# Moving the top-k scratch to another PSUM bank, reordering the first two batches, and giving the value projection one PSUM bank per head tile

A Trainium2 kernel in raw Bass, reviewed for correctness before it was run.

## The reference

~~~python
import numpy as np
import jax
import jax.numpy as jnp
def _softmax(x, axis=-1):
    return jax.nn.softmax(x, axis=axis)
def _gelu(x):
    return jax.nn.gelu(x, approximate=True)
def _silu(x):
    return jax.nn.silu(x)
def _sigmoid(x):
    return jax.nn.sigmoid(x)
def _layernorm(x, axis=-1, eps=1e-05):
    m = jnp.mean(x, axis=axis, keepdims=True)
    v = jnp.var(x, axis=axis, keepdims=True)
    return (x - m) / jnp.sqrt(v + eps)
def _scatter_add(tgt, idx, src, axis=0):
    return tgt.at[idx].add(src)
def _segment_sum(src, seg, n):
    return jax.ops.segment_sum(src, seg, n)
kernel_name = 'mk_xattn_seq_d1_seqx_r2_07db13'
def setup_inputs(seed: int=0):
    np.random.seed(seed)
    _w = jnp.asarray
    def _rec_inputs():
        import jax
        import jax.numpy as jnp
        _rk = jax.random.key(seed)
        x = -7.109e-05 + 0.9999 * jax.random.normal(jax.random.fold_in(_rk, 1), (8, 224, 512), jnp.float32)
        _lenS = 224 - jax.random.randint(jax.random.fold_in(_rk, 7), (8,), 0, max(1, 224 // 4) + 1, jnp.int32)
        _lenS2 = 750 - jax.random.randint(jax.random.fold_in(_rk, 8), (8,), 0, max(1, 750 // 4) + 1, jnp.int32)
        _ctx_1024P = jax.random.normal(jax.random.fold_in(_rk, 11), (8, 16, 512), jnp.float32)
        _ctx_1024c = jax.random.dirichlet(jax.random.fold_in(_rk, 511), 0.3 * jnp.ones((16,), jnp.float32), (8, 750))
        _ctx_1024t = jnp.einsum('bsk,bkd->bsd', _ctx_1024c, _ctx_1024P)
        _ctx_1024t = _ctx_1024t * jax.lax.rsqrt(jnp.mean(jnp.square(_ctx_1024t)) + 1e-12) * 0.953939
        ctx_1024 = -5.72187e-05 + 0.999849 * (_ctx_1024t + 0.3 * jax.random.normal(jax.random.fold_in(_rk, 611), (8, 750, 512), jnp.float32))
        return (x, ctx_1024)
    x, ctx_1024 = _rec_inputs()
    def _L0_xattn_setup():
        import jax, jax.numpy as jnp
        import numpy as np
        TOPK = 10
        NUM_HEADS = 16
        key = jax.random.key(seed)
        ks = jax.random.split(key, 8)
        B, N, S, D = (32, 1024, 1024, 512)
        sc = 1.0 / np.sqrt(D)
        return {'base_hidden': jax.random.normal(ks[0], (B, N, D), jnp.float32), 'scaffold_hidden': jax.random.normal(ks[1], (B, S, D), jnp.float32), 'in_proj_w': jax.random.normal(ks[2], (3 * D, D), jnp.float32) * sc, 'in_proj_b': jax.random.normal(ks[3], (3 * D,), jnp.float32) * 0.02, 'out_w': jax.random.normal(ks[4], (D, D), jnp.float32) * sc, 'out_b': jax.random.normal(ks[5], (D,), jnp.float32) * 0.02, 'score_w': jax.random.normal(ks[6], (1, D), jnp.float32) * sc, 'score_b': jax.random.normal(ks[7], (1,), jnp.float32) * 0.02}
    _L0_xattn_all = _L0_xattn_setup()
    _L0_xattn_in = {k: v for k, v in _L0_xattn_all.items() if k in ('in_proj_w', 'in_proj_b', 'out_w', 'out_b', 'score_w', 'score_b')}
    del _L0_xattn_all
    return {'x': x, 'ctx_1024': ctx_1024, 'L0_xattn_in_proj_w': _L0_xattn_in['in_proj_w'], 'L0_xattn_in_proj_b': _L0_xattn_in['in_proj_b'], 'L0_xattn_out_w': _L0_xattn_in['out_w'], 'L0_xattn_out_b': _L0_xattn_in['out_b'], 'L0_xattn_score_w': _L0_xattn_in['score_w'], 'L0_xattn_score_b': _L0_xattn_in['score_b']}
def reference(x, ctx_1024, L0_xattn_in_proj_w, L0_xattn_in_proj_b, L0_xattn_out_w, L0_xattn_out_b, L0_xattn_score_w, L0_xattn_score_b):
    import jax
    import jax.numpy as jnp
    def _L0_xattn_ref(base_hidden, scaffold_hidden, in_proj_w, in_proj_b, out_w, out_b, score_w, score_b):
        import jax, jax.numpy as jnp
        import numpy as np
        TOPK = 10
        NUM_HEADS = 16
        B, N, D = base_hidden.shape
        H = NUM_HEADS
        dh = D // H
        scores = jnp.einsum('bnd,d->bn', base_hidden, score_w[0]) + score_b[0]
        _, topk_idx = jax.lax.top_k(scores, TOPK)
        sparse_hidden = jnp.take_along_axis(base_hidden, topk_idx[:, :, None], axis=1)
        Wq, Wk, Wv = jnp.split(in_proj_w, 3, axis=0)
        bq, bk, bv = jnp.split(in_proj_b, 3)
        q = (sparse_hidden @ Wq.T + bq).reshape(B, TOPK, H, dh).transpose(0, 2, 1, 3)
        k = (scaffold_hidden @ Wk.T + bk).reshape(B, -1, H, dh).transpose(0, 2, 1, 3)
        v = (scaffold_hidden @ Wv.T + bv).reshape(B, -1, H, dh).transpose(0, 2, 1, 3)
        scale = 1.0 / np.sqrt(dh).astype(np.float32)
        logits = jnp.einsum('bhqd,bhkd->bhqk', q, k) * scale
        attn = jax.nn.softmax(logits, axis=-1)
        o = jnp.einsum('bhqk,bhkd->bhqd', attn, v).transpose(0, 2, 1, 3).reshape(B, TOPK, D)
        attn_out = o @ out_w.T + out_b
        return base_hidden.at[jnp.arange(B)[:, None], topk_idx].set(attn_out)
    x = _L0_xattn_ref(x, ctx_1024, L0_xattn_in_proj_w, L0_xattn_in_proj_b, L0_xattn_out_w, L0_xattn_out_b, L0_xattn_score_w, L0_xattn_score_b)
    return x
_drawn_inputs = setup_inputs
def setup_inputs(seed=0):
    import zlib
    import numpy as np
    out = dict(_drawn_inputs(seed))
    spreads = {}
    factors = {'L0_xattn_in_proj_b': 8.0, 'L0_xattn_out_b': 8.0}
    for name, (base, spread) in spreads.items():
        noise = np.random.default_rng([zlib.crc32(name.encode()), seed]).standard_normal(out[name].shape)
        drawn = base * np.exp(spread * noise) if base else spread * noise
        out[name] = jnp.asarray(drawn.astype(out[name].dtype))
    for name, factor in factors.items():
        out[name] = (out[name] * factor).astype(out[name].dtype)
    return out
~~~

## The kernel before

This version passed the check below.

~~~python
from contextlib import ExitStack
import concourse.bass as bass
from concourse import mybir
F32 = mybir.dt.float32
I32 = mybir.dt.int32
U32 = mybir.dt.uint32
ALU = mybir.AluOpType
ACT = mybir.ActivationFunctionType
AX = mybir.AxisListType
RMAX = bass.bass_isa.ReduceOp.max
B, N, D, S = 8, 224, 512, 750
HEADS, TOPK = 16, 10
DH = D // HEADS
P = 128
DT = D // P
HPT = P // DH
S_T = 6
S_P = S // S_T
BANK_T = S_T // 2
X_P = N // 2
HQ = HEADS * TOPK
GROUPS = [(0, 2), (2, B)]
GB = max(b1 - b0 for b0, b1 in GROUPS)
BQ = B * TOPK
SCALE = float(DH) ** -0.5
LOWEST = -3.4028234663852886e38
QK_STEPS = DT + 1
QK_UNITS = 2 * QK_STEPS
WARM_SCORES, WARM_CHOICE, WARM_GATHER = 11, 13, 16
CTX_MAIN = 120
def build(nc, x, ctx_rows, ctx_cols, wq, wk, wv, wo, in_bias, out_b, score_w, score_b, out):
    x_rows = x.rearrange("b n d -> (b n) d")
    out_rows = out.rearrange("b n d -> (b n) d")
    x_pairs = x.rearrange("b (p j) d -> p b j d", j=2)
    out_pairs = out.rearrange("b (p j) d -> p b j d", j=2)
    stack = ExitStack()
    with stack:
        def sb(name, shape, dt=F32):
            return stack.enter_context(nc.sbuf_tensor(name, shape, dt))
        def ps(name, shape):
            return stack.enter_context(nc.psum_tensor(name, shape, F32))
        def sem(name):
            return stack.enter_context(nc.semaphore(name))
        x_sb = sb("x_sb", [X_P, B, 2, D])
        wq_sb = sb("wq_sb", [P, DT, D])
        wk_sb = sb("wk_sb", [P, DT, D])
        wv_sb = sb("wv_sb", [P, DT, D])
        wo_sb = sb("wo_sb", [P, DT, D])
        bias_sb = sb("bias_sb", [P, 3, DT])
        out_b_sb = sb("out_b_sb", [BQ, D])
        score_w_sb = sb("score_w_sb", [X_P, D])
        score_b_sb = sb("score_b_sb", [GB, 1])
        ctx_c = [sb(f"ctx_c{n}", [P, DT, S_T, S_P]) for n in range(2)]
        ctx_r = [sb(f"ctx_r{n}", [S_P, S_T, D]) for n in range(2)]
        ident = sb("ident", [P, P])
        ones = sb("ones", [P, P])
        own_batch = sb("own_batch", [GB, GB, TOPK])
        row_base_i = sb("row_base_i", [GB, len(GROUPS)], I32)
        row_base = sb("row_base", [GB, len(GROUPS)])
        products = [sb(f"product{j}", [X_P, D]) for j in range(2)]
        scores = sb("scores", [X_P, 2, B])
        score_rows = sb("score_rows", [GB, N])
        score_rest = sb("score_rest", [GB, N])
        top = sb("top", [GB, 16])
        top_idx = sb("top_idx", [GB, 16], U32)
        idx_diag = sb("idx_diag", [GB, len(GROUPS), BQ])
        row_idx = [sb(f"row_idx{g}", [b1 * TOPK, 1], U32) for g, (b0, b1) in enumerate(GROUPS)]
        picked = [sb(f"picked{g}", [b1 * TOPK, D]) for g, (b0, b1) in enumerate(GROUPS)]
        picked_T = [sb(f"picked_T{g}", [P, DT, b1 * TOPK]) for g, (b0, b1) in enumerate(GROUPS)]
        key_bias = sb("key_bias", [P, DT, P])
        q_diag = [sb(f"q_diag{g}", [P, DT, b1 - b0, HPT, TOPK])
                  for g, (b0, b1) in enumerate(GROUPS)]
        qk = sb("qk", [P, B, QK_STEPS, HQ])
        col_max = sb("col_max", [S_P, HQ])
        all_max = sb("all_max", [S_P, HQ])
        shift = sb("shift", [S_P, HQ])
        probs = [sb(f"probs{n}", [S_P, S_T, HQ]) for n in range(2)]
        prob_sum = [sb(f"prob_sum{n}", [S_P, HQ]) for n in range(2)]
        inv_sum = sb("inv_sum", [P, HQ])
        mix = sb("mix", [P, DT, HEADS, BQ])
        o_T = sb("o_T", [P, DT, BQ])
        y_sb = sb("y_sb", [BQ, D])
        logits_ps = [ps(f"logits_ps{n}", [P, 2, 512]) for n in range(2)]
        mix_ps = [ps(f"mix_ps{n}", [P, 512]) for n in range(2)]
        misc_ps = [ps(f"misc_ps{n}", [P, 512]) for n in range(2)]
        fold_ps = mix_ps + misc_ps
        x_in = [sem(f"x_in{b}") for b in range(B)]
        score_w_in, score_b_in, bias_in, out_b_in = sem("score_w_in"), sem("score_b_in"), sem("bias_in"), sem("out_b_in")
        wq_in, wk_in, wv_in, wo_in = sem("wq_in"), sem("wk_in"), sem("wv_in"), sem("wo_in")
        ctx_c_in = [sem(f"ctx_c_in{n}") for n in range(2)]
        ctx_r_in = [sem(f"ctx_r_in{n}") for n in range(2)]
        consts_cleared, consts_done, vec_consts = sem("consts_cleared"), sem("consts_done"), sem("vec_consts")
        scored, scores_T, topk_step = sem("scored"), sem("scores_T"), sem("topk_step")
        idx_diag_done, idx_moved, idx_ready = sem("idx_diag_done"), sem("idx_moved"), sem("idx_ready")
        gathered = [sem(f"gathered{g}") for g in range(len(GROUPS))]
        picked_T_ps, picked_T_done = sem("picked_T_ps"), sem("picked_T_done")
        q_ps, q_done = sem("q_ps"), sem("q_done")
        qk_ps, qk_done = sem("qk_ps"), sem("qk_done")
        logits_done, max_done, max_step, shift_done = sem("logits_done"), sem("max_done"), sem("max_step"), sem("shift_done")
        shifted, exp_done, sum_done, den_done = sem("shifted"), sem("exp_done"), sem("sum_done"), sem("den_done")
        inv_done = sem("inv_done")
        mix_ready = [sem(f"mix_ready{n}") for n in range(2)]
        mix_out = [sem(f"mix_out{n}") for n in range(2)]
        o_ps, o_done, y_ps, y_done = sem("o_ps"), sem("o_done"), sem("y_ps"), sem("y_done")
        x_copied, scattered = sem("x_copied"), sem("scattered")
        block = stack.enter_context(nc.Block())
        @block.sync
        def _(sp):
            def load_cols(b, n):
                sp.dma_start(ctx_c[n][:, :, :, :], ctx_cols[b, :, :, :, :]).then_inc(ctx_c_in[n], 16)
            def load_rows(b, n):
                sp.dma_start(ctx_r[n][0:CTX_MAIN, :, :], ctx_rows[b, 0:CTX_MAIN, :, :]).then_inc(ctx_r_in[n], 16)
                sp.dma_start(ctx_r[n][CTX_MAIN:S_P, :, :], ctx_rows[b, CTX_MAIN:S_P, :, :]).then_inc(ctx_r_in[n], 16)
            def load_x(b0, b1):
                for b in range(b0, b1):
                    sp.dma_start(x_sb[:, b, :, :], x_pairs[:, b, :, :]).then_inc(x_in[b], 16)
            def copy_x(b):
                sp.dma_start(out_pairs[:, b, :, :], x_sb[:, b, :, :]).then_inc(x_copied, 16)
            load_x(*GROUPS[0])
            sp.dma_start(wq_sb[:, :, :], wq).then_inc(wq_in, 16)
            sp.dma_start(wk_sb[:, :, :], wk).then_inc(wk_in, 16)
            load_x(GROUPS[1][0], GROUPS[1][0] + 2)
            sp.wait_ge(gathered[0], 16)
            load_cols(0, 0)
            load_cols(1, 1)
            load_x(GROUPS[1][0] + 2, B)
            load_rows(0, 0)
            load_rows(1, 1)
            for b in range(B):
                sp.wait_ge(x_in[b], 16)
            with sp.Fori(0, B // 2 - 1) as i:
                for n in range(2):
                    b = i * 2 + (2 + n)
                    sp.wait_ge(logits_done, i * 2 + (1 + n))
                    load_cols(b, n)
                    sp.wait_ge(mix_ready[1], i * 2 + (1 + n))
                    load_rows(b, n)
                    copy_x(i * 2 + n)
            copy_x(B - 2)
            copy_x(B - 1)
            sp.dma_start(wv_sb[:, :, :], wv).then_inc(wv_in, 16)
            sp.dma_start(wo_sb[:, :, :], wo).then_inc(wo_in, 16)
            sp.wait_ge(scattered, 16)
        @block.gpsimd
        def _(pool):
            pool.memset(ident[:, :], 0.0).then_inc(consts_cleared, 1)
            pool.memset(own_batch[:, :, :], 0.0).then_inc(consts_cleared, 1)
            pool.memset(idx_diag[:, :, :], 0.0).then_inc(consts_done, 1)
            pool.wait_ge(consts_cleared, 2)
            pool.affine_select(out=ident[:, :], in_=ident[:, :], compare_op=ALU.not_equal, fill=1.0,
                               base=0, pattern=[[-1, P]], channel_multiplier=1).then_inc(consts_done, 1)
            pool.affine_select(out=own_batch[:, :, :], in_=own_batch[:, :, :], compare_op=ALU.not_equal, fill=1.0,
                               base=0, pattern=[[-1, GB], [0, TOPK]], channel_multiplier=1).then_inc(consts_done, 1)
            pool.iota(row_base_i[:, :], pattern=[[GROUPS[1][0] * N, len(GROUPS)]], base=0, channel_multiplier=N)\
                .then_inc(consts_done, 1)
            def gather(g):
                pool.wait_ge(idx_ready, g + 1)
                pool.indirect_dma_start(out=picked[g][:, :], out_offset=None, in_=x_rows,
                                        in_offset=bass.IndirectOffsetOnAxis(ap=row_idx[g][:, 0:1], axis=0))\
                    .then_inc(gathered[g], 16)
            gather(0)
            for b in range(B):
                if b in (GROUPS[0][0], GROUPS[1][0]):
                    pool.wait_ge(qk_done, QK_UNITS if b < GROUPS[1][0] else 2 * QK_UNITS)
                pool.wait_ge(max_done, b + 1)
                pool.wait_ge(shifted, b)
                pool.tensor_tensor(col_max[:, :], col_max[:, :], qk[0:S_P, b, DT, :], ALU.add).then_inc(max_step, 1)
                pool.wait_ge(max_step, b * 2 + 1)
                pool.partition_all_reduce(all_max[:, :], col_max[:, :], S_P, RMAX).then_inc(max_step, 1)
                pool.wait_ge(max_step, b * 2 + 2)
                pool.tensor_tensor(shift[:, :], qk[0:S_P, b, DT, :], all_max[:, :], ALU.subtract).then_inc(shift_done, 1)
                if b == 1:
                    gather(1)
            pool.wait_ge(x_copied, 16 * B)
            pool.wait_ge(y_done, 2)
            pool.indirect_dma_start(out=out_rows, out_offset=bass.IndirectOffsetOnAxis(ap=row_idx[1][:, 0:1], axis=0),
                                    in_=y_sb[:, :], in_offset=None).then_inc(scattered, 16)
        @block.scalar
        def _(act):
            act.dma_start(score_w_sb[:, :], score_w.broadcast_to([X_P, D])).then_inc(score_w_in, 16)
            act.dma_start(score_b_sb[:, :], score_b.broadcast_to([GB, 1])).then_inc(score_b_in, 16)
            act.dma_start(bias_sb[:, :, :], in_bias).then_inc(bias_in, 16)
            def copy_queries(g):
                b0, b1 = GROUPS[g]
                act.wait_ge(picked_T_ps, g + 1)
                nc.scalar.activation(picked_T[g][:, :, :], misc_ps[1][:, 0:DT * b1 * TOPK]
                                     .rearrange("p (t q) -> p t q", t=DT), ACT.Copy).then_inc(picked_T_done, 1)
                for u in range(QK_UNITS):
                    half, step = u // QK_STEPS, u % QK_STEPS
                    act.wait_ge(qk_ps, g * QK_UNITS + u + 1)
                    nc.scalar.activation(
                        qk[:, b0:b1, step, half * (HQ // 2):(half + 1) * (HQ // 2)].rearrange("p b (e c) -> p e b c", e=2),
                        fold_ps[u % 4][:, 0:HQ // 2 * (b1 - b0)].rearrange("p (e b c) -> p e b c", e=2, b=b1 - b0),
                        ACT.Copy).then_inc(qk_done, 1)
            def exponential(b, n):
                act.wait_ge(shifted, b + 1)
                nc.scalar.activation(probs[n][:, :, :], probs[n][:, :, :], ACT.Exp, scale=SCALE).then_inc(exp_done, 1)
            copy_queries(0)
            act.dma_start(out_b_sb[:, :], out_b.broadcast_to([BQ, D])).then_inc(out_b_in, 16)
            exponential(0, 0)
            exponential(1, 1)
            copy_queries(1)
            with act.Fori(1, B // 2) as i:
                exponential(i * 2, 0)
                exponential(i * 2 + 1, 1)
        @block.vector
        def _(dve):
            def score(b):
                dve.wait_ge(x_in[b], 16)
                for j in range(2):
                    if b:
                        dve.wait_ge(scored, 2 * b + j - 1)
                    nc.vector.tensor_tensor_reduce(
                        out=products[j][:, :], in0=x_sb[:, b, j, :], in1=score_w_sb[:, :], scale=1.0, scalar=0.0,
                        op0=ALU.mult, op1=ALU.add, accum_out=scores[:, j, b:b + 1]).then_inc(scored, 1)
            def choose(g):
                b0, b1 = GROUPS[g]
                nb = b1 - b0
                steps = [0]
                def link(ins):
                    steps[0] += 1
                    ins.then_inc(topk_step, 1)
                    dve.wait_ge(topk_step, 6 * g + steps[0])
                dve.wait_ge(scores_T, g + 1)
                link(nc.vector.tensor_scalar(
                    score_rows[0:nb, :].rearrange("b (p j) -> b j p", j=2),
                    logits_ps[0][0:nb, 0, 0:N].rearrange("b (j p) -> b j p", j=2), score_b_sb[0:nb, 0:1], None, ALU.add))
                link(nc.vector.max(top[0:nb, 0:8], score_rows[0:nb, :]))
                link(nc.vector.max_index(top_idx[0:nb, 0:8], top[0:nb, 0:8], score_rows[0:nb, :]))
                link(nc.vector.match_replace(score_rest[0:nb, :], top[0:nb, 0:8], score_rows[0:nb, :], LOWEST))
                link(nc.vector.max(top[0:nb, 8:16], score_rest[0:nb, :]))
                link(nc.vector.max_index(top_idx[0:nb, 8:16], top[0:nb, 8:16], score_rest[0:nb, :]))
                nc.vector.scalar_tensor_tensor(
                    out=idx_diag[0:nb, g, b0 * TOPK:b1 * TOPK].rearrange("p (b q) -> p b q", q=TOPK),
                    in0=top_idx[0:nb, 0:TOPK].unsqueeze(1).broadcast_to([nb, nb, TOPK]),
                    scalar=row_base[0:nb, g:g + 1], in1=own_batch[0:nb, 0:nb, :], op0=ALU.add, op1=ALU.mult)\
                    .then_inc(idx_diag_done, 1)
            def move_idx(g):
                dve.wait_ge(idx_moved, g + 1)
                nc.vector.tensor_copy(row_idx[g][:, :], logits_ps[0][0:GROUPS[g][1] * TOPK, 1, 0:1]).then_inc(idx_ready, 1)
            def spread_queries(g):
                b0, b1 = GROUPS[g]
                nb = b1 - b0
                for half in range(2):
                    dve.wait_ge(q_ps, 2 * g + half + 1)
                    for h in range(HPT):
                        rows = slice(h * DH, (h + 1) * DH)
                        last = nc.vector.tensor_tensor(
                            q_diag[g][rows, 2 * half:2 * half + 2, :, h, :],
                            misc_ps[half][rows, 0:2 * nb * TOPK].rearrange("p (t b q) -> p t b q", t=2, b=nb),
                            bias_sb[rows, 0, 2 * half:2 * half + 2].unsqueeze(2).unsqueeze(3)
                            .broadcast_to([DH, 2, nb, TOPK]), ALU.add)
                    last.then_inc(q_done, 1)
            def tiles(n):
                return logits_ps[n][0:S_P, :, 0:BANK_T * HQ].rearrange("p k (t c) -> p k t c", t=BANK_T)
            def find_max(b, n):
                dve.wait_ge(logits_done, b + 1)
                nc.vector.tensor_reduce(col_max[:, :], tiles(n).rearrange("p k t c -> p c k t"), AX.XY, ALU.max)\
                    .then_inc(max_done, 1)
            def subtract_max(b, n, waits_mix):
                dve.wait_ge(shift_done, b + 1)
                if waits_mix:
                    dve.wait_ge(mix_ready[1], b - 1)
                nc.vector.tensor_tensor(
                    probs[n][:, :, :].rearrange("p (k t) c -> p k t c", k=2), tiles(n),
                    shift[:, :].unsqueeze(1).unsqueeze(2).broadcast_to([S_P, 2, BANK_T, HQ]), ALU.add)\
                    .then_inc(shifted, 1)
            def sum_probs(b, n, waits_den):
                dve.wait_ge(exp_done, b + 1)
                if waits_den:
                    dve.wait_ge(den_done, b - 1)
                nc.vector.tensor_reduce(prob_sum[n][:, :], probs[n][:, :, :].rearrange("p t c -> p c t"), AX.X, ALU.add)\
                    .then_inc(sum_done, 1)
            def invert(b):
                dve.wait_ge(den_done, b + 1)
                if not isinstance(b, int) or b:
                    dve.wait_ge(mix_out[1], b)
                nc.vector.reciprocal(inv_sum[:, :], misc_ps[0][:, 0:HQ]).then_inc(inv_done, 1)
            def normalise(b, half):
                dve.wait_ge(inv_done, b + 1)
                dve.wait_ge(mix_ready[half], b + 1)
                nc.vector.tensor_tensor(
                    mix[:, 2 * half:2 * half + 2, :, bass.ds(b * TOPK, TOPK)],
                    mix_ps[half][:, 0:2 * HQ].rearrange("p (t h q) -> p t h q", t=2, h=HEADS),
                    inv_sum[:, :].rearrange("p (h q) -> p h q", h=HEADS).unsqueeze(1).broadcast_to([P, 2, HEADS, TOPK]),
                    ALU.mult).then_inc(mix_out[half], 1)
            def batch(b, n, waits=True):
                find_max(b, n)
                invert(b - 1)
                normalise(b - 1, 0)
                subtract_max(b, n, waits)
                normalise(b - 1, 1)
                sum_probs(b, n, waits)
            def finish_heads(k, c0, c1):
                dve.wait_ge(o_ps, k + 1)
                nc.vector.tensor_tensor(
                    o_T[:, :, c0:c1], misc_ps[1][:, 0:DT * (c1 - c0)].rearrange("p (t q) -> p t q", t=DT),
                    bias_sb[:, 2, :].unsqueeze(2).broadcast_to([P, DT, c1 - c0]), ALU.add).then_inc(o_done, 1)
            def finish_output():
                dve.wait_ge(out_b_in, 16)
                for half in range(2):
                    cols = slice(half * (D // 2), (half + 1) * (D // 2))
                    dve.wait_ge(y_ps, half + 1)
                    nc.vector.tensor_tensor(y_sb[:, cols], logits_ps[0][0:BQ, half, 0:D // 2], out_b_sb[:, cols],
                                            ALU.add).then_inc(y_done, 1)
            for g in range(len(GROUPS)):
                nc.vector.memset(q_diag[g][:, :, :, :, :], 0.0).then_inc(vec_consts, 1)
            nc.vector.memset(ones[:, :], 1.0).then_inc(vec_consts, 1)
            dve.wait_ge(consts_done, 4)
            nc.vector.tensor_copy(row_base[:, :], row_base_i[:, :]).then_inc(vec_consts, 1)
            dve.wait_ge(vec_consts, 4)
            dve.wait_ge(score_w_in, 16)
            score(0)
            score(1)
            dve.wait_ge(score_b_in, 16)
            choose(0)
            move_idx(0)
            dve.wait_ge(bias_in, 16)
            nc.vector.tensor_copy(key_bias[:, :, :], bias_sb[:, 1, :].unsqueeze(2).broadcast_to([P, DT, P]))\
                .then_inc(vec_consts, 1)
            spread_queries(0)
            score(2)
            score(3)
            score(4)
            score(5)
            find_max(0, 0)
            score(6)
            score(7)
            subtract_max(0, 0, False)
            find_max(1, 1)
            sum_probs(0, 0, False)
            choose(1)
            subtract_max(1, 1, False)
            move_idx(1)
            invert(0)
            normalise(0, 0)
            sum_probs(1, 1, False)
            normalise(0, 1)
            invert(1)
            normalise(1, 0)
            normalise(1, 1)
            spread_queries(1)
            find_max(2, 0)
            subtract_max(2, 0, True)
            sum_probs(2, 0, True)
            with dve.Fori(1, B // 2 - 1) as i:
                batch(i * 2 + 1, 1)
                batch(i * 2 + 2, 0)
            batch(B - 1, 1)
            finish_heads(0, 0, (B - 2) * TOPK)
            invert(B - 1)
            normalise(B - 1, 0)
            normalise(B - 1, 1)
            finish_heads(1, (B - 2) * TOPK, BQ)
            finish_output()
        @block.tensor
        def _(pe):
            def keep_warm(n):
                for _ in range(n):
                    nc.tensor.matmul(logits_ps[1][:, 1, 0:P], ones[:, :], ones[:, :], start=True, stop=True)
            def transpose_scores(g):
                b0, b1 = GROUPS[g]
                pe.wait_ge(scored, 2 * b1)
                if g:
                    pe.wait_ge(shifted, 1)
                for j in range(2):
                    last = nc.tensor.transpose(logits_ps[0][0:b1 - b0, 0, j * X_P:(j + 1) * X_P],
                                               scores[:, j, b0:b1], ident[0:X_P, 0:X_P])
                last.then_inc(scores_T, 1)
            def move_idx(g):
                pe.wait_ge(idx_diag_done, g + 1)
                for k in range(g + 1):
                    b0, b1 = GROUPS[k]
                    last = nc.tensor.matmul(logits_ps[0][0:GROUPS[g][1] * TOPK, 1, 0:1],
                                            idx_diag[0:b1 - b0, k, 0:GROUPS[g][1] * TOPK], ones[0:b1 - b0, 0:1],
                                            start=(k == 0), stop=(k == g))
                last.then_inc(idx_moved, 1)
            def transpose_picked(g):
                nq = GROUPS[g][1] * TOPK
                pe.wait_ge(gathered[g], 16)
                if g:
                    pe.wait_ge(qk_done, g * QK_UNITS)
                for t in range(DT):
                    last = nc.tensor.transpose(misc_ps[1][:, t * nq:(t + 1) * nq], picked[g][:, t * P:(t + 1) * P],
                                               ident[0:nq, 0:nq])
                last.then_inc(picked_T_ps, 1)
            def project_queries(g):
                b0, b1 = GROUPS[g]
                nq = (b1 - b0) * TOPK
                pe.wait_ge(picked_T_done, g + 1)
                if g:
                    pe.wait_ge(inv_done, 2)
                for half in range(2):
                    for k in range(2):
                        e = 2 * half + k
                        for t in range(DT):
                            last = nc.tensor.matmul(misc_ps[half][:, k * nq:(k + 1) * nq], wq_sb[:, t, e * P:(e + 1) * P],
                                                    picked_T[g][:, t, b0 * TOPK:b1 * TOPK], start=(t == 0), stop=(t == DT - 1))
                    last.then_inc(q_ps, 1)
            def fold_keys(g):
                w = HPT * TOPK * (GROUPS[g][1] - GROUPS[g][0])
                pe.wait_ge(q_done, 2 * g + 1)
                for u in range(QK_UNITS):
                    half, step = u // QK_STEPS, u % QK_STEPS
                    if u >= 4:
                        pe.wait_ge(qk_done, g * QK_UNITS + u - 3)
                    elif u < 2 and g:
                        pe.wait_ge(mix_out[u], GROUPS[0][1])
                    if u == 3:
                        pe.wait_ge(q_done, 2 * g + 2)
                    for k in range(2):
                        e = 2 * half + k
                        keys = wk_sb[:, e, step * P:(step + 1) * P] if step < DT else key_bias[:, e, :]
                        last = nc.tensor.matmul(fold_ps[u % 4][:, k * w:(k + 1) * w], keys,
                                                q_diag[g][:, e, :, :, :].rearrange("p b h q -> p (b h q)"),
                                                start=True, stop=True)
                    last.then_inc(qk_ps, 1)
            def logits(b, n, use, waits_slot):
                pe.wait_ge(ctx_c_in[n], use * 16 + 16)
                if waits_slot:
                    pe.wait_ge(shifted, b - 1)
                for t in range(S_T):
                    for f in range(DT):
                        last = nc.tensor.matmul(
                            logits_ps[n][0:S_P, t // BANK_T, (t % BANK_T) * HQ:(t % BANK_T + 1) * HQ],
                            ctx_c[n][:, f, t, :], qk[:, b, f, :], start=(f == 0), stop=(f == DT - 1))
                last.then_inc(logits_done, 1)
            def weigh(b, n, use, between=None):
                pe.wait_ge(ctx_r_in[n], use * 32 + 32)
                pe.wait_ge(exp_done, b + 1)
                for half in range(2):
                    if not isinstance(b, int) or b:
                        pe.wait_ge(mix_out[half], b)
                    for f in range(2):
                        for t in range(S_T):
                            c = (2 * half + f) * P
                            last = nc.tensor.matmul(mix_ps[half][:, f * HQ:(f + 1) * HQ], ctx_r[n][:, t, c:c + P],
                                                    probs[n][:, t, :], start=(t == 0), stop=(t == S_T - 1))
                    last.then_inc(mix_ready[half], 1)
                    if half == 0:
                        pe.wait_ge(sum_done, b + 1)
                        if not isinstance(b, int) or b:
                            pe.wait_ge(inv_done, b)
                        nc.tensor.matmul(misc_ps[0][:, 0:HQ], ones[0:S_P, :], prob_sum[n][:, :],
                                         start=True, stop=True).then_inc(den_done, 1)
                        if between is not None:
                            between()
            def project_values(k, b0, b1):
                w = (b1 - b0) * TOPK
                if k:
                    pe.wait_ge(o_done, k)
                for t in range(DT):
                    if t % 2 == 0:
                        pe.wait_ge(mix_out[t // 2], b1)
                    for e in range(DT):
                        for h in range(HPT):
                            c = e * P + h * DH
                            last = nc.tensor.matmul(misc_ps[1][h * DH:(h + 1) * DH, e * w:(e + 1) * w],
                                                    wv_sb[:, t, c:c + DH], mix[:, t, e * HPT + h, b0 * TOPK:b1 * TOPK],
                                                    start=(t == 0 and e == 0), stop=(t == DT - 1), skip_group_check=True)
                last.then_inc(o_ps, 1)
            def project_output():
                pe.wait_ge(o_done, 2)
                for half in range(2):
                    cols = slice(half * (D // 2), (half + 1) * (D // 2))
                    for e in range(DT):
                        last = nc.tensor.matmul(logits_ps[0][0:BQ, half, 0:D // 2], o_T[:, e, :], wo_sb[:, e, cols],
                                                start=(e == 0), stop=(e == DT - 1))
                    last.then_inc(y_ps, 1)
            pe.wait_ge(consts_done, 4)
            pe.wait_ge(vec_consts, 3)
            keep_warm(WARM_SCORES)
            transpose_scores(0)
            keep_warm(WARM_CHOICE)
            move_idx(0)
            keep_warm(WARM_GATHER)
            transpose_picked(0)
            keep_warm(2)
            pe.wait_ge(wq_in, 16)
            project_queries(0)
            pe.wait_ge(wk_in, 16)
            pe.wait_ge(vec_consts, 5)
            fold_keys(0)
            keep_warm(2)
            pe.wait_ge(qk_done, QK_UNITS - 1)
            logits(0, 0, 0, False)
            logits(1, 1, 0, False)
            transpose_scores(1)
            weigh(0, 0, 0)
            move_idx(1)
            weigh(1, 1, 0, between=lambda: transpose_picked(1))
            project_queries(1)
            fold_keys(1)
            pe.wait_ge(qk_done, 2 * QK_UNITS - 1)
            pe.wait_ge(idx_ready, 2)
            logits(2, 0, 1, True)
            with pe.Fori(1, B // 2 - 1) as i:
                logits(i * 2 + 1, 1, i, True)
                weigh(i * 2, 0, i)
                logits(i * 2 + 2, 0, i + 1, True)
                weigh(i * 2 + 1, 1, i)
            logits(B - 1, 1, B // 2 - 1, True)
            weigh(B - 2, 0, B // 2 - 1)
            pe.wait_ge(wv_in, 16)
            project_values(0, 0, B - 2)
            weigh(B - 1, 1, B // 2 - 1)
            project_values(1, B - 2, B)
            keep_warm(2)
            pe.wait_ge(wo_in, 16)
            project_output()
def kernel(x, ctx_1024, L0_xattn_in_proj_w, L0_xattn_in_proj_b, L0_xattn_out_w, L0_xattn_out_b,
           L0_xattn_score_w, L0_xattn_score_b):
    import numpy as np
    import concourse.bacc as bacc
    from concourse.bass_utils import run_bass_kernel_spmd
    ctx = np.asarray(ctx_1024)
    in_w = np.asarray(L0_xattn_in_proj_w)
    def in_major(w):
        return w.reshape(D, DT, P).transpose(2, 1, 0)
    arrays = {
        "x": np.asarray(x),
        "ctx_rows": ctx.reshape(B, S_P, S_T, D),
        "ctx_cols": ctx.reshape(B, S_P, S_T, DT, P).transpose(0, 4, 3, 2, 1),
        "wq": in_major(in_w[0:D]),
        "wk": in_w[D:2 * D].reshape(DT, P, D).transpose(1, 0, 2),
        "wv": in_major(in_w[2 * D:3 * D]),
        "wo": in_major(np.asarray(L0_xattn_out_w)),
        "in_bias": np.asarray(L0_xattn_in_proj_b).reshape(3, DT, P).transpose(2, 0, 1),
        "out_b": np.asarray(L0_xattn_out_b).reshape(1, D),
        "score_w": np.asarray(L0_xattn_score_w).reshape(1, D),
        "score_b": np.asarray(L0_xattn_score_b).reshape(1, 1),
    }
    nc = bacc.Bacc("TRN2", target_bir_lowering=False, num_devices=1)
    feeds, args = {}, []
    for name, a in arrays.items():
        a = np.ascontiguousarray(a)
        feeds[name + "_dram"] = a
        args.append(nc.dram_tensor(name + "_dram", a.shape, mybir.dt.from_np(a.dtype), kind="ExternalInput").ap())
    out = nc.dram_tensor("out_dram", (B, N, D), F32, kind="ExternalOutput").ap()
    build(nc, *args, out)
    return run_bass_kernel_spmd(nc, [feeds], core_ids=[0]).results[0]["out_dram"]
~~~

## The change

The score transposes and the index move leave `logits_ps[0]` for `misc_ps[1]`, so the second group's top-k can start in the middle of batch 1's logits and its gather can be issued earlier. The value projection gets one PSUM bank per output tile through `heads_ps`. The vector engine can then add the bias to each tile as it finishes, and the output projection can start on the first tile instead of waiting for all four. The trailing `keep_warm(2)` goes because the PE should no longer idle there.

~~~diff
--- before.py
+++ after.py
@@ -26,8 +26,9 @@
 LOWEST = -3.4028234663852886e38
 QK_STEPS = DT + 1
 QK_UNITS = 2 * QK_STEPS
 WARM_SCORES, WARM_CHOICE, WARM_GATHER = 11, 13, 16
+GATHER_AFTER = 1
 CTX_MAIN = 120
 def build(nc, x, ctx_rows, ctx_cols, wq, wk, wv, wo, in_bias, out_b, score_w, score_b, out):
     x_rows = x.rearrange("b n d -> (b n) d")
     out_rows = out.rearrange("b n d -> (b n) d")
@@ -82,8 +83,9 @@
         y_sb = sb("y_sb", [BQ, D])
         logits_ps = [ps(f"logits_ps{n}", [P, 2, 512]) for n in range(2)]
         mix_ps = [ps(f"mix_ps{n}", [P, 512]) for n in range(2)]
         misc_ps = [ps(f"misc_ps{n}", [P, 512]) for n in range(2)]
+        heads_ps = [misc_ps[1][:, :], misc_ps[0][:, :], logits_ps[1][:, 0, :], logits_ps[1][:, 1, :]]
         fold_ps = mix_ps + misc_ps
         x_in = [sem(f"x_in{b}") for b in range(B)]
         score_w_in, score_b_in, bias_in, out_b_in = sem("score_w_in"), sem("score_b_in"), sem("bias_in"), sem("out_b_in")
         wq_in, wk_in, wv_in, wo_in = sem("wq_in"), sem("wk_in"), sem("wv_in"), sem("wo_in")
@@ -168,9 +170,9 @@
                 pool.wait_ge(max_step, b * 2 + 1)
                 pool.partition_all_reduce(all_max[:, :], col_max[:, :], S_P, RMAX).then_inc(max_step, 1)
                 pool.wait_ge(max_step, b * 2 + 2)
                 pool.tensor_tensor(shift[:, :], qk[0:S_P, b, DT, :], all_max[:, :], ALU.subtract).then_inc(shift_done, 1)
-                if b == 1:
+                if b == GATHER_AFTER:
                     gather(1)
             pool.wait_ge(x_copied, 16 * B)
             pool.wait_ge(y_done, 2)
             pool.indirect_dma_start(out=out_rows, out_offset=bass.IndirectOffsetOnAxis(ap=row_idx[1][:, 0:1], axis=0),
@@ -223,9 +225,9 @@
                     dve.wait_ge(topk_step, 6 * g + steps[0])
                 dve.wait_ge(scores_T, g + 1)
                 link(nc.vector.tensor_scalar(
                     score_rows[0:nb, :].rearrange("b (p j) -> b j p", j=2),
-                    logits_ps[0][0:nb, 0, 0:N].rearrange("b (j p) -> b j p", j=2), score_b_sb[0:nb, 0:1], None, ALU.add))
+                    misc_ps[1][0:nb, 0:N].rearrange("b (j p) -> b j p", j=2), score_b_sb[0:nb, 0:1], None, ALU.add))
                 link(nc.vector.max(top[0:nb, 0:8], score_rows[0:nb, :]))
                 link(nc.vector.max_index(top_idx[0:nb, 0:8], top[0:nb, 0:8], score_rows[0:nb, :]))
                 link(nc.vector.match_replace(score_rest[0:nb, :], top[0:nb, 0:8], score_rows[0:nb, :], LOWEST))
                 link(nc.vector.max(top[0:nb, 8:16], score_rest[0:nb, :]))
@@ -236,9 +238,9 @@
                     scalar=row_base[0:nb, g:g + 1], in1=own_batch[0:nb, 0:nb, :], op0=ALU.add, op1=ALU.mult)\
                     .then_inc(idx_diag_done, 1)
             def move_idx(g):
                 dve.wait_ge(idx_moved, g + 1)
-                nc.vector.tensor_copy(row_idx[g][:, :], logits_ps[0][0:GROUPS[g][1] * TOPK, 1, 0:1]).then_inc(idx_ready, 1)
+                nc.vector.tensor_copy(row_idx[g][:, :], misc_ps[1][0:GROUPS[g][1] * TOPK, N:N + 1]).then_inc(idx_ready, 1)
             def spread_queries(g):
                 b0, b1 = GROUPS[g]
                 nb = b1 - b0
                 for half in range(2):
@@ -291,12 +293,12 @@
                 subtract_max(b, n, waits)
                 normalise(b - 1, 1)
                 sum_probs(b, n, waits)
             def finish_heads(k, c0, c1):
-                dve.wait_ge(o_ps, k + 1)
-                nc.vector.tensor_tensor(
-                    o_T[:, :, c0:c1], misc_ps[1][:, 0:DT * (c1 - c0)].rearrange("p (t q) -> p t q", t=DT),
-                    bias_sb[:, 2, :].unsqueeze(2).broadcast_to([P, DT, c1 - c0]), ALU.add).then_inc(o_done, 1)
+                for e in range(DT):
+                    dve.wait_ge(o_ps, DT * k + e + 1)
+                    nc.vector.tensor_tensor(o_T[:, e, c0:c1], heads_ps[e][:, 0:c1 - c0],
+                                            bias_sb[:, 2, e:e + 1].broadcast_to([P, c1 - c0]), ALU.add).then_inc(o_done, 1)
             def finish_output():
                 dve.wait_ge(out_b_in, 16)
                 for half in range(2):
                     cols = slice(half * (D // 2), (half + 1) * (D // 2))
@@ -326,15 +328,15 @@
             find_max(0, 0)
             score(6)
             score(7)
             subtract_max(0, 0, False)
+            choose(1)
             find_max(1, 1)
             sum_probs(0, 0, False)
-            choose(1)
-            subtract_max(1, 1, False)
             move_idx(1)
             invert(0)
             normalise(0, 0)
+            subtract_max(1, 1, False)
             sum_probs(1, 1, False)
             normalise(0, 1)
             invert(1)
             normalise(1, 0)
@@ -361,18 +363,18 @@
             def transpose_scores(g):
                 b0, b1 = GROUPS[g]
                 pe.wait_ge(scored, 2 * b1)
                 if g:
-                    pe.wait_ge(shifted, 1)
+                    pe.wait_ge(qk_done, QK_UNITS)
                 for j in range(2):
-                    last = nc.tensor.transpose(logits_ps[0][0:b1 - b0, 0, j * X_P:(j + 1) * X_P],
+                    last = nc.tensor.transpose(misc_ps[1][0:b1 - b0, j * X_P:(j + 1) * X_P],
                                                scores[:, j, b0:b1], ident[0:X_P, 0:X_P])
                 last.then_inc(scores_T, 1)
             def move_idx(g):
                 pe.wait_ge(idx_diag_done, g + 1)
                 for k in range(g + 1):
                     b0, b1 = GROUPS[k]
-                    last = nc.tensor.matmul(logits_ps[0][0:GROUPS[g][1] * TOPK, 1, 0:1],
+                    last = nc.tensor.matmul(misc_ps[1][0:GROUPS[g][1] * TOPK, N:N + 1],
                                             idx_diag[0:b1 - b0, k, 0:GROUPS[g][1] * TOPK], ones[0:b1 - b0, 0:1],
                                             start=(k == 0), stop=(k == g))
                 last.then_inc(idx_moved, 1)
             def transpose_picked(g):
@@ -414,17 +416,19 @@
                         last = nc.tensor.matmul(fold_ps[u % 4][:, k * w:(k + 1) * w], keys,
                                                 q_diag[g][:, e, :, :, :].rearrange("p b h q -> p (b h q)"),
                                                 start=True, stop=True)
                     last.then_inc(qk_ps, 1)
-            def logits(b, n, use, waits_slot):
+            def logits(b, n, use, waits_slot, between=None):
                 pe.wait_ge(ctx_c_in[n], use * 16 + 16)
                 if waits_slot:
                     pe.wait_ge(shifted, b - 1)
                 for t in range(S_T):
                     for f in range(DT):
                         last = nc.tensor.matmul(
                             logits_ps[n][0:S_P, t // BANK_T, (t % BANK_T) * HQ:(t % BANK_T + 1) * HQ],
                             ctx_c[n][:, f, t, :], qk[:, b, f, :], start=(f == 0), stop=(f == DT - 1))
+                    if between is not None and t == S_T // 2:
+                        between()
                 last.then_inc(logits_done, 1)
             def weigh(b, n, use, between=None):
                 pe.wait_ge(ctx_r_in[n], use * 32 + 32)
                 pe.wait_ge(exp_done, b + 1)
@@ -437,34 +441,38 @@
                             last = nc.tensor.matmul(mix_ps[half][:, f * HQ:(f + 1) * HQ], ctx_r[n][:, t, c:c + P],
                                                     probs[n][:, t, :], start=(t == 0), stop=(t == S_T - 1))
                     last.then_inc(mix_ready[half], 1)
                     if half == 0:
+                        if between is not None:
+                            between()
                         pe.wait_ge(sum_done, b + 1)
                         if not isinstance(b, int) or b:
                             pe.wait_ge(inv_done, b)
                         nc.tensor.matmul(misc_ps[0][:, 0:HQ], ones[0:S_P, :], prob_sum[n][:, :],
                                          start=True, stop=True).then_inc(den_done, 1)
-                        if between is not None:
-                            between()
             def project_values(k, b0, b1):
                 w = (b1 - b0) * TOPK
+                pe.wait_ge(shifted, B)
+                pe.wait_ge(inv_done, B - 1 + k)
                 if k:
-                    pe.wait_ge(o_done, k)
-                for t in range(DT):
-                    if t % 2 == 0:
-                        pe.wait_ge(mix_out[t // 2], b1)
+                    pe.wait_ge(o_done, DT)
+                for half in range(2):
+                    pe.wait_ge(mix_out[half], b1)
                     for e in range(DT):
-                        for h in range(HPT):
-                            c = e * P + h * DH
-                            last = nc.tensor.matmul(misc_ps[1][h * DH:(h + 1) * DH, e * w:(e + 1) * w],
-                                                    wv_sb[:, t, c:c + DH], mix[:, t, e * HPT + h, b0 * TOPK:b1 * TOPK],
-                                                    start=(t == 0 and e == 0), stop=(t == DT - 1), skip_group_check=True)
-                last.then_inc(o_ps, 1)
+                        for t in range(2 * half, 2 * half + 2):
+                            for h in range(HPT):
+                                c = e * P + h * DH
+                                last = nc.tensor.matmul(heads_ps[e][h * DH:(h + 1) * DH, 0:w], wv_sb[:, t, c:c + DH],
+                                                        mix[:, t, e * HPT + h, b0 * TOPK:b1 * TOPK],
+                                                        start=(t == 0), stop=(t == DT - 1), skip_group_check=True)
+                        if half:
+                            last.then_inc(o_ps, 1)
             def project_output():
-                pe.wait_ge(o_done, 2)
                 for half in range(2):
                     cols = slice(half * (D // 2), (half + 1) * (D // 2))
                     for e in range(DT):
+                        if half == 0:
+                            pe.wait_ge(o_done, DT + e + 1)
                         last = nc.tensor.matmul(logits_ps[0][0:BQ, half, 0:D // 2], o_T[:, e, :], wo_sb[:, e, cols],
                                                 start=(e == 0), stop=(e == DT - 1))
                     last.then_inc(y_ps, 1)
             pe.wait_ge(consts_done, 4)
@@ -483,12 +491,10 @@
             fold_keys(0)
             keep_warm(2)
             pe.wait_ge(qk_done, QK_UNITS - 1)
             logits(0, 0, 0, False)
-            logits(1, 1, 0, False)
-            transpose_scores(1)
-            weigh(0, 0, 0)
-            move_idx(1)
+            logits(1, 1, 0, False, between=lambda: transpose_scores(1))
+            weigh(0, 0, 0, between=lambda: move_idx(1))
             weigh(1, 1, 0, between=lambda: transpose_picked(1))
             project_queries(1)
             fold_keys(1)
             pe.wait_ge(qk_done, 2 * QK_UNITS - 1)
@@ -504,9 +510,8 @@
             pe.wait_ge(wv_in, 16)
             project_values(0, 0, B - 2)
             weigh(B - 1, 1, B // 2 - 1)
             project_values(1, B - 2, B)
-            keep_warm(2)
             pe.wait_ge(wo_in, 16)
             project_output()
 def kernel(x, ctx_1024, L0_xattn_in_proj_w, L0_xattn_in_proj_b, L0_xattn_out_w, L0_xattn_out_b,
            L0_xattn_score_w, L0_xattn_score_b):
~~~

## The check

The check is the build for the chip, then a run in the instruction-level simulator with its race detector on. The run must end, and the outputs must be finite and agree with the reference within bounds. The ways it can end:

A. it passes
B. a data race: two accesses to the same memory (SBUF, PSUM or DRAM) that nothing orders, a PSUM bank conflict among them
C. a semaphore race: a wait that different increments can meet, or an increment or clear that is not ordered with a wait and can change what the wait sees
D. deadlock or hang: instructions wait on each other for ever, whether the build finds the cycle, the simulator stops, or the run times out
E. NaN or inf turns up in an output or on the way
F. wrong values: finite, but they differ from the reference by more than the check allows
G. a read of memory that was never written or still holds another tile's data, or an access out of bounds
H. the build refuses the kernel: no space, an operand or instruction that the hardware rules do not allow, or a check of the builder such as low-precision accumulation
I. the chip stops the program with an error

## The review, before the run

**Top-k scratch in `misc_ps[1]`.** `transpose_scores(0)` writes columns 0:224 and `move_idx(0)` writes column 224. The second write waits for `idx_diag_done`, which follows the vector engine's read of the scores, so clearing the bank's written bits harms nothing. `transpose_picked(0)` overwrites the bank only after `gathered[0]`, which follows `idx_ready` through the Pool queue.

For group 1, `pe.wait_ge(qk_done, QK_UNITS)` covers ACT's read of fold unit 7, the last earlier user of the bank. `transpose_picked(1)` follows `gathered[1]` in the same way. Safe.

**Reordered start, checked for deadlock.**
- `logits(1, 1)` stops after t=3 until `scored` reaches 16. DVE reaches `score(7)` needing only `logits_done` 1, which `logits(0)` has already given.
- `choose(1)` needs `scores_T` 2, and `find_max(1, 1)` needs `logits_done` 2; both come from that same PE call.
- `move_idx(1)` sits in `weigh(0)`, which needs `exp_done` 1 and `idx_diag_done` 2. `idx_diag_done` 2 comes from DVE work placed before DVE's own `move_idx(1)`, and `exp_done` 1 comes from ACT after `shifted` 1, which DVE also raises before it.
- `subtract_max(1, 1)` now follows `normalise(0, 0)`. Pool issues `shift_done` 2 before it blocks in `gather(1)`.
- `transpose_picked(1)` now precedes the denominator matmul and, apart from `qk_done` 10, which PE has already waited for in `transpose_scores(1)`, needs only `gathered[1]`.

No cycle found.

**Accumulation in `project_values`.** Each `e` has its own bank, and each `h` its own 32-partition quadrant. `start=(t == 0)` therefore clears only its own group (PSUM page of the Trainium skill: bank × quadrants written). Sixteen groups stay open across the two halves, four in each of four different banks. Correct.

**Counts.** `o_ps` rises 4 per call against waits of `DT * k + e + 1`. `o_done` rises to 8 against waits of 4 and then 5 to 8. `y_done` is unchanged at 2. All match.

**Reuse of the `heads_ps` banks at the tail.** This is the place that deserves the least trust.
- `logits_ps[1]`, tiles 2 and 3: `pe.wait_ge(shifted, B)` covers the last reads by `find_max(7)` and `subtract_max(7)`. Removing `keep_warm(2)` avoids a write to tile 3. Safe.
- `misc_ps[1]`, tile 0: no other user this late. Safe.
- `misc_ps[0]`, tile 1: on entry, `pe.wait_ge(inv_done, B - 1 + k)` covers the old denominator. The other direction is not covered.

PE runs `project_values(0, 0, B - 2)`, then `weigh(B - 1, ...)`, then `project_values(1, ...)`. The weigh in the middle issues `nc.tensor.matmul(misc_ps[0][:, 0:HQ], ones[0:S_P, :], prob_sum[n][:, :], ...)`, which writes columns 0:160. `finish_heads(0, ...)` reads `heads_ps[1][:, 0:60]`, which is `misc_ps[0][:, 0:60]`.

Before that matmul, PE waits for `ctx_r_in[1]` 128, `exp_done` 8, `mix_out[0]` 7, `sum_done` 8 and `inv_done` 7. On DVE, `sum_done` 8 comes from `sum_probs(7)`, the instruction just before `finish_heads(0)`. `inv_done` 7 and `mix_out[0]` 7 are earlier still, and `exp_done` 8 follows `shifted` 8, also earlier.

The first signals after the read are `o_done` 2, `inv_done` 8 and `mix_out` 8. PE looks at none of them before the denominator matmul; `pe.wait_ge(o_done, DT)` comes only in the second `project_values`.

So nothing orders DVE's read of tile 1 before PE's overwrite of the same bytes. They also share a bank and quadrants, where overlapping access is a collision on the chip. The old code kept heads in `misc_ps[1]` and the denominator in `misc_ps[0]`, so `weigh` needed no such wait.

In time, the twelve first-half matmuls probably let DVE finish first, so the values may come out right. A detector that follows ordering would still report it.

**Project output.** Half 0 waits per tile and half 1 follows in PE order. `logits_ps[0]` was last read by `subtract_max(6)`, covered by `shifted` 8. Safe.

**Shapes.** `bias_sb[:, 2, e:e + 1].broadcast_to(...)` and slices of the `heads_ps` views are legal forms. PSUM stays at 8 banks.

A 9%, B 84%, C 1%, D 2%, E 0.5%, F 1.5%, G 0.5%, H 1%, I 0.5%.

Forecast: B

## The result

The version failed with a data race.

~~~text
PsumBankConflict: PSUM bank conflict (core 0): PE WRITE(misc_ps0) and the earlier DVE READ(misc_ps0) both use PSUM bank 6, partitions 0-31, and nothing orders them: the earlier instruction is DVE instruction #116 and engine PE is only synchronized with DVE instructions through #114. Two engines may not access one 2048-byte PSUM bank within the same 32-partition quadrant at the same time, reads included and whether or not their bytes overlap (here partitions 0-127 on DVE and 0-127 on PE): the bank is one single-ported RAM per partition and the hardware does not arbitrate. On trn2 the NEFF runs to completion and NRT reports TRAINIUM_NC_ERROR_TYPE_PSUM_COLLISION (NRT_EXEC_COMPLETED_WITH_ERR, code 1004), a colliding read can return corrupted data and a colliding Activation or DVE write is mostly dropped; measured for every pairing of a PE write, an Activation read or write and a DVE read or write in one block, clean across quadrants and across banks. Order the two with a semaphore wait, or put them on different banks. (neuron-cc's scheduler fences such pairs, in a pass concourse does not run; Tile serializes the accesses to each PSUM bank.)
Prior Instruction I-532 : DVE TensorTensor wait:S[o_ps]>=2 out=[dt.float32@o_T_set+80:[[320, 128], [1, 60]]] in=[dt.float32@misc_ps0_set:[[512, 128], [1, 60]], dt.float32@bias_sb_set+9:[[12, 128], [0, 60]]] op=AluOpType.add  update:S[o_done]++1
Current Instruction I-1196 :  PE Matmult wait:S[inv_done]>=7 out=[dt.float32@misc_ps0_set:[[512, 128], [1, 160]]] in=[dt.float32@prob_sum1_set:[[160, 125], [1, 160]], dt.float32@ones_set:[[128, 125], [1, 128]]] start_tensor_calc=True stop_tensor_calc=True tile_size=(128, 128) tile_position=(0, 0)  update:S[den_done]++1
~~~

## The repair

A later version passed the same check. Against the failing version:

~~~diff
--- before.py
+++ after.py
@@ -509,7 +509,7 @@
             weigh(B - 2, 0, B // 2 - 1)
             pe.wait_ge(wv_in, 16)
             project_values(0, 0, B - 2)
-            weigh(B - 1, 1, B // 2 - 1)
+            weigh(B - 1, 1, B // 2 - 1, between=lambda: pe.wait_ge(o_done, DT))
             project_values(1, B - 2, B)
             pe.wait_ge(wo_in, 16)
             project_output()
~~~

## Why

**The new sharing.** The change adds `heads_ps = [misc_ps[1][:, :], misc_ps[0][:, :], logits_ps[1][:, 0, :], logits_ps[1][:, 1, :]]`. Head tile 1 of the value projection now lives in `misc_ps[0]`. That bank also receives the softmax denominators, through `nc.tensor.matmul(misc_ps[0][:, 0:HQ], ones[0:S_P, :], prob_sum[n][:, :], ...)` in `weigh`. Before the change the heads were in `misc_ps[1]`, which `weigh` does not write at the tail.

**The order on PE.** The tail runs `project_values(0, 0, B - 2)`, then `weigh(B - 1, 1, B // 2 - 1)`, then `project_values(1, B - 2, B)`. So a denominator matmul writes columns 0:160 of `misc_ps[0]` between the two projections.

**The order on DVE.** `batch(B - 1, 1)` ends with `sum_probs`. Then `finish_heads(0, 0, (B - 2) * TOPK)` issues four adds. The one for e = 1 waits for `o_ps` 2 and reads `heads_ps[1][:, 0:60]`, which is columns 0:60 of `misc_ps[0]`.

**What PE knows at its write.** Before the matmul PE has waited for `ctx_r_in[1]` 128, `exp_done` 8, `mix_out[0]` 7, `sum_done` 8 and `inv_done` 7. The latest DVE instruction behind any of these is `sum_probs(7)`, through `sum_done` 8. The e = 0 add is the next DVE instruction and the e = 1 add the one after it.

The tool's numbers fit this: PE is synchronized through #114 and the read is #116. Counting the vector block, with both loop trips and with each of the sixteen scoring instructions taken as two, makes `sum_probs(7)` number 114. Taking them as two is a reading of the numbering, not something the tool states.

The printed operands settle the identity without it. The read waits `S[o_ps]>=2`, writes `o_T_set+80` (tile 1, since BQ is 80) and takes 60 columns. The write waits `S[inv_done]>=7`, reads `prob_sum1_set` and covers 160 columns.

The code does hold a wait on the adds, `pe.wait_ge(o_done, DT)`, but it stands in the second `project_values`, after the denominator matmul. It protects the second projection's writes and comes too late for this one.

**The repair.** The last `weigh` receives `between=lambda: pe.wait_ge(o_done, DT)`. The callback stands after the matmul that raises `mix_ready[0]` and before the `sum_done` wait and the denominator matmul. `o_done` reaches 4 only when all four adds of `finish_heads(0)` are complete, so the e = 1 read precedes the overwrite. This cures the race, because it makes a real completion order between the read and the write.

It adds no cycle. The adds' own waits are for `o_ps` 1 to 4, whose increments stand earlier on PE in `project_values(0, ...)`, and the DVE work ahead of them waits for no PE instruction that comes after the callback. On DVE they stand before `invert(B - 1)`, the first instruction that needs the new denominator.

The placement in `between` depends on the failing version having moved that callback ahead of the denominator matmul. In its old position, after the matmul, the same wait would not have ordered anything here. With the repair, the `o_done` wait in `project_values(1, ...)` is already satisfied and is redundant. By counting, a wait for `o_done` 2 would cover the e = 1 read as well, since DVE runs the adds in order (not run).

The moved top-k scratch, the reordered first batches, the per-tile `o_ps` and `o_done` counts and the removed `keep_warm(2)` are not the cause of the conflict. The passing version keeps all of them unchanged.

**Not settled.** The evidence does not show how close in time the two accesses came, or whether the failing version's values would have been right.

## On a chip

It can do harm: the PSUM page of the Trainium skill and the tool message say that accesses by two engines to one bank and quadrant at the same time are not arbitrated, end with status 1004 and can return wrong data to the reader. If DVE ran later still, it would read denominators instead of heads, which follows from the code's overlapping columns 0:60 and 0:160. Whether the accesses really overlap on a chip depends on timing, and no chip run is shown.

## The review in hindsight

The review forecast B and named the pair that the tool reported. The deciding step was listing every wait before the denominator matmul and asking which DVE instruction each one proves complete: "On DVE, `sum_done` 8 comes from `sum_probs(7)`, the instruction just before `finish_heads(0)`." That is the tool's boundary, with the e = 1 add two instructions past it.

It got there by checking `misc_ps[0]` in both directions. The entry wait `pe.wait_ge(inv_done, B - 1 + k)` covers the old denominator, and the review went on to ask what covers the new one. It also saw that `pe.wait_ge(o_done, DT)` stands too late, which is the wait the repair repeats at an earlier point. Its caution that the values might come out right in time did not change the forecast, and the run did not test it. No real flaw shows in the steps that mattered.

## What to carry to other kernels

When a result moves into a PSUM bank that already has a periodic user, check both directions: the new writer against the old reader, and the old user's next write against the new reader. For that next write, list the waits in front of it and find the last instruction on the other engine that they prove complete; any later read of the bank that must come before the write is not yet ordered with it. A wait that exists but stands after the overwriting instruction does not protect the read from that instruction. Disjoint columns do not help, because the unit of conflict between engines is the bank and quadrant.
